# A change to a kernel

A Trainium2 kernel in raw Bass. Each change is traced through the code before it is run; then its result is given, and at the end why.

## The inputs

From the reference program:

~~~python
kernel_name = 'mk_adaln_d2_jaxref_r8_ca90e5'
~~~

The reference program's inputs, by name, type and shape:

~~~text
L0_attn_hidden_states: float32 [8, 256, 128]
L0_attn_Wq: float32 [128, 128]
L0_attn_bq: float32 [128]
L0_attn_Wv: float32 [128, 128]
L0_attn_bv: float32 [128]
L0_attn_anomaly_matrix: float32 [128, 128]
L0_ffn_router_w: float32 [128, 8]
L0_ffn_router_b: float32 [8]
L0_ffn_sw1: float32 [128, 256]
L0_ffn_sb1: float32 [256]
L0_ffn_sw2: float32 [256, 128]
L0_ffn_sb2: float32 [128]
L0_ffn_rw1: float32 [8, 128, 256]
L0_ffn_rb1: float32 [8, 256]
L0_ffn_rw2: float32 [8, 256, 128]
L0_ffn_rb2: float32 [8, 128]
L0_c: float32 [8, 128]
L0_wmod: float32 [128, 768]
L1_attn_Wq: float32 [128, 128]
L1_attn_bq: float32 [128]
L1_attn_Wk: float32 [128, 128]
L1_attn_bk: float32 [128]
L1_attn_Wv: float32 [128, 128]
L1_attn_bv: float32 [128]
L1_attn_temperature: float32 [16, 1, 1]
L1_ffn_gate_w: float32 [8, 128]
L1_ffn_w_gate: float32 [8, 128, 176]
L1_ffn_w_up: float32 [8, 128, 176]
L1_ffn_w_down: float32 [8, 176, 128]
L1_ffn_sw_gate: float32 [128, 176]
L1_ffn_sw_up: float32 [128, 176]
L1_ffn_sw_down: float32 [176, 128]
L1_ffn_shared_gate_w: float32 [1, 128]
L1_c: float32 [8, 128]
L1_wmod: float32 [128, 768]
~~~

## The kernel

This version passes the check below. Parts that the changes do not touch are left out, as marked.

~~~python
from contextlib import ExitStack
import concourse.bass as bass
from concourse import mybir
D = 128
B, S = 8, 256
TOK = B * S
NT = TOK // D
TPB = S // D
NP = B // 2
TPP = NT // NP
PT = TOK // NP
E = 8
# ... lines 13 to 17 left out
FP = C1 * D
HEADS, DH = 16, 8
HPG = 4
NG = B * HEADS // HPG
# ... lines 22 to 29 left out
def two_block_adaln(nc, a, out, scratch):
# ... lines 31 to 33 left out
    with ExitStack() as ctx:
        def sb(name, shape, dt=fp32):
            return ctx.enter_context(nc.sbuf_tensor(name, shape, dt))
        def sem(name):
            return ctx.enter_context(nc.semaphore(name))
# ... lines 39 to 45 left out
        with ExitStack() as early:
            def sb_early(name, shape, dt=fp32):
                return early.enter_context(nc.sbuf_tensor(name, shape, dt))
            PR = sb_early("PR", [128, NT, S])
            PRT = sb_early("PRT", [128, B, TPB, S])
# ... lines 51 to 54 left out
            mrow0 = sb_early("mrow0", [128, B, D])
# ... lines 56 to 66 left out
        with ExitStack() as first:
            stage0 = first.enter_context(nc.sbuf_tensor("stage0", [128, 2 * STEPS0 * D], fp32))
# ... lines 69 to 84 left out
        WH = sb("WH", [128, 3 * FP], fp32r)
        WL = sb("WL", [128, 3 * FP], fp32r)
        wmod = sb("wmod", [128, 2, 6 * D])
        act_out = wmod[:, :, :].rearrange("p l n -> p (l n)").rearrange("p (r n) -> p r n", r=3)
        cT = sb("cT", [128, 2, B]); scT = sb("scT", [128, 2, B])
        G = sb("G", [128, GR, PT])
        mrow1 = sb("mrow1", [128, B, D])
        mcol = sb("mcol", [128, 2, 6, B])
        gtmc = sb("gtmc", [128, 2, B])
# ... lines 94 to 98 left out
        nm0 = sb("nm0", [128, NT]); warm = sb("warm", [128, 1]); gr = sb("gr", [B, 2 * D]); grt = sb("grt", [B, 2 * D]); Z0 = sb("Z0", [128, NT])
# ... lines 100 to 114 left out
        P = ctx.enter_context(nc.psum_tensor("P", [128, 8, PT], fp32))
        names = ["ld_c", "ld_i", "ld_mod0", "ld_mod1", "ld_b", "ld_w0", "ld_v0", "ld_up0", "ld_down0", "ld_w1", "ld_r1", "silu_done",
                 "mod_ps", "mod_sb", "mod_done", "gates_ready", "gate_ps", "gate_sb", "rows_ready", "rows_out", "wt_clear",
# ... lines 118 to 121 left out
                 "w0_high", "w0_low", "zeroed", "stage_loaded", "w1_high", "w1_low",
# ... lines 123 to 134 left out
        ao_out = [sem(f"ao_out{b}") for b in range(B)]
        ao_in = [sem(f"ao_in{b}") for b in range(B)]
# ... lines 137 to 145 left out
        def half(p):
            return slice(TPP * (p % 2), TPP * (p % 2) + TPP)
        def summed(n):
            return min(n, NP) * STEPS0 + max(n - NP, 0) * C1
        def cols(p):
            return slice(PT * p, PT * p + PT)
        def block0(i):
            return (i + E * C0) % STEPS0
        def experts_of(n):
            i = n % C1
            rows = range(i * D, i * D + D)
            return sorted({min(r // H1, E) for r in rows})
        def gate_loads(q):
            return 1 if q < NP * E else len(experts_of(q - NP * E))
        def gates_loaded(q):
            return 16 * sum(gate_loads(m) for m in range(q % GR, q + 1, GR))
        def gates_used(q):
            return C0 * (q + 1) if q < NP * E else NP * E * C0 + q - NP * E + 1
        N_LD = {"ld_c": 3, "ld_i": 1, "ld_mod0": 1, "ld_mod1": 1, "ld_b": 7, "ld_w0": 3, "ld_v0": 2, "ld_up0": 2, "ld_down0": 2, "ld_w1": 6, "ld_r1": 2}
        @block.sync
        def _(sp):
            def load(dst, src, name):
                sp.dma_start(dst, src).then_inc(s[name], 16)
            def load_x(p):
                sp.dma_start(X[:, TPP * p:TPP * p + TPP, :],
                             a["x"].rearrange("(t p) d -> p t d", p=128)[:, TPP * p:TPP * p + TPP, :]
                             ).then_inc(ld_x[p], 16)
            load_x(0)
            load(cT[:, 0, :], a["c0T"], "ld_c")
            load(cT[:, 1, :], a["c1T"], "ld_c")
# ... lines 176 to 194 stand in the diff
            load(b1v[:, :], a["L1_attn_bv"].partition_broadcast(128), "ld_b")
            load(iota[:, :], a["iota"].partition_broadcast(128), "ld_b")
            load(rb0[:, :], a["L0_ffn_router_b"].partition_broadcast(128), "ld_b")
            load(ub0[:, :, :], a["ub0T"].rearrange("p (e c) -> p e c", c=C0), "ld_b")
            load(sb2[:, :], per_partition(a["L0_ffn_sb2"], 1), "ld_b")
            sp.wait_ge(s["pool_const"], 4)
            load(db0[0:E, :], a["L0_ffn_rb2"], "ld_b")
            sp.wait_ge(s["rows_ready"], 1)
            sp.dma_start(scratch["gr"].rearrange("l b d -> b l d"), gr[:, :].rearrange("b (l d) -> b l d", l=2)
                         ).then_inc(s["rows_out"], 16)
            sp.wait_ge(s["rows_out"], 16)
            for l, dst in ((0, mrow0), (1, mrow1)):
                sp.dma_start(dst[:, :, :].rearrange("p b d -> p (b d)"),
                             scratch["gr"][l].rearrange("b d -> (b d)").partition_broadcast(D)).then_inc(mrow_in[l], 16)
            load(w1q[:, :], a["L1_attn_Wq"], "ld_w1")
            load(w1vk[:, 0:D], a["L1_attn_Wv"], "ld_w1")
            load(w1vk[:, D:2 * D], a["L1_attn_Wk"], "ld_w1")
            load(b1q[:, :], per_partition(a["L1_attn_bq"], 1), "ld_w1")
            load(b1k, a["L1_attn_bk"].partition_broadcast(128), "ld_w1")
            load(temp[:, :], a["tempT"], "ld_w1")
            load(rw1[:, 0:E], a["gate_wT"], "ld_r1")
            load(rw1[:, E:E + 1], a["shared_gateT"], "ld_r1")
            def load_experts_1(w):
                sp.wait_ge(s["zeroed"], w + 1)
                if w < 2:
                    routed, shared = (("L1_ffn_w_gate", "L1_ffn_sw_gate"), ("L1_ffn_w_up", "L1_ffn_sw_up"))[w]
# ... lines 221 to 312 left out
            attention_out(B - 4)
            attention_out(B - 3)
# ... lines 315 to 317 left out
            attention_out(B - 2)
            attention_out(B - 1)
# ... lines 320 to 324 left out
                    gates_store(NP + p)
                gate_load(NP * E + n)
                if p >= 1 and i == 12:
                    store_rows(p - 1)
            store_rows(NP - 1)
            sp.wait_ge(stored, 16 * NP)
        @block.gpsimd
        def _(pool):
            nc.gpsimd.memset(ones[:, :], 1.0).then_inc(s["pool_const"], 1)
            nc.gpsimd.memset(mhalf[:, :], -0.5).then_inc(s["pool_const"], 1)
            nc.gpsimd.memset(phalf[:, :], 0.5).then_inc(s["pool_const"], 1)
            nc.gpsimd.memset(db0[:, :], 0.0).then_inc(s["pool_const"], 1)
            nc.gpsimd.memset(WT[:, :, :], 0.0).then_inc(s["wt_clear"], 1)
            pool.wait_ge(s["pool_const"], 4)
            def root(k, p):
                pool.wait_ge(s[f"ve_ready{k}"], p + 1)
                ts = slice(TPP * p, TPP * p + TPP)
                nc.gpsimd.tensor_tensor(rstd[:, k, ts], ve[:, k, ts], mhalf[:, 0:TPP], ALU.pow
                                        ).then_inc(s[f"rstd_ready{k}"], 1)
            def norm(p):
                pool.wait_ge(s["ss_ready"], p + 1)
                ts = slice(TPP * p, TPP * p + TPP)
                nc.gpsimd.tensor_tensor(nrm[:, ts], ss[:, ts], phalf[:, 0:TPP], ALU.pow
                                        ).then_inc(s["nrm_ready"], 1)
            def add_attention0(b):
                pool.wait_ge(s["c0_read"], b + 1)
# ... lines 351 to 361 stand in the diff
                nc.gpsimd.tensor_tensor(XL[:, p % 2, :], XT[:, cols(p)], XH[:, p % 2, :].bitcast(fp32), ALU.subtract
                                        ).then_inc(s["xl_ready"], 1)
            root(0, 0)
            root(0, 1)
            norm(0)
# ... lines 367 to 384 stand in the diff
            low_input(0, 0)
            for b in range(4, B):
                add_attention0(b)
            def low_part(u, source):
                pool.wait_ge(s["high_ready"], u + 1)
                if u >= 3:
                    pool.wait_ge(s["down_done"], u - 2)
                nc.gpsimd.tensor_tensor(hidl[:, u % 3, :], source, hidh[:, u % 3, :].bitcast(fp32), ALU.subtract
                                        ).then_inc(s["low_ready"], 1)
            for u in range(NP * STEPS0):
                p, i = divmod(u, STEPS0)
                low_part(u, act_out[:, u % 3, :] if i < C0 else hidf0[:, u % 4, :])
                if p + 1 < NP and i == 4:
                    low_input(0, p + 1)
                if p >= 1 and i == 8:
                    root(2, p - 1)
                if p + 2 < NP and i == 6:
                    root(1, p + 2)
            def clear(w):
                if w == 0:
                    pool.wait_ge(s["down_done"], summed(NP))
                    pool.wait_ge(s["low_ready"], NP * STEPS0)
                else:
                    pool.wait_ge(s["w1_low"], 4 * w)
                if w < 2:
                    nc.gpsimd.memset(stage1[:, F1:FP], 0.0).then_inc(s["zeroed"], 1)
                else:
                    nc.gpsimd.memset(stage1[:, FP - D:FP], 0.0).then_inc(s["zeroed"], 1)
            def split(w, q):
                pool.wait_ge(s["stage_loaded"], 16 * (2, 4, 7)[w])
                c = slice(q * FP // 4, (q + 1) * FP // 4)
                d = slice(w * FP + q * FP // 4, w * FP + (q + 1) * FP // 4)
                nc.gpsimd.tensor_copy(WH[:, d], stage1[:, c]).then_inc(s["w1_high"], 1)
                pool.wait_ge(s["w1_high"], 4 * w + q + 1)
                nc.gpsimd.tensor_tensor(WL[:, d], stage1[:, c], WH[:, d].bitcast(fp32), ALU.subtract
# ... lines 420 to 432 left out
            def attention_residual(b):
                ts = slice(TPB * b, TPB * b + TPB)
# ... lines 435 to 470 left out
        def _(dve):
# ... lines 472 to 483 left out
            def pair(p):
                return slice(TPP * p, TPP * p + TPP)
# ... lines 486 to 501 left out
            def ln_apply(k, p, half=None):
# ... lines 503 to 505 left out
                for t in {None: tiles(p), 0: tiles(p)[0:2], 1: tiles(p)[2:4]}[half]:
                    last = v.tensor_scalar(SC[:, t, :], X[:, t, :], mv[:, k, t, 0:1],
                                           rstd[:, k, t:t + 1], ALU.subtract, ALU.mult)
                if half != 0:
                    last.then_inc(s[f"xn_ready{k}"], 1)
            def router_logits(l, p):
# ... lines 512 to 521 left out
                v.tensor_tensor(ld[:, ts, 0:E], lg[:, ts, 0:E],
                                nmr[:, ts].unsqueeze(2).broadcast_to([128, TPP, E]), ALU.subtract
# ... lines 524 to 561 left out
                bank = (bank_y0, bank_y1)[l][p]
                for h in range(2):
                    b = 2 * p + h
                    last = v.tensor_scalar(yT[:, n % 2, h * S:(h + 1) * S], P[:, bank, h * S:(h + 1) * S],
                                           sb2[:, :] if l == 0 else 0.0, mcol[:, l, 5, b:b + 1], ALU.add, ALU.mult)
                last.then_inc(s["y_sb"], 1)
            def add_experts(l, p):
                n = NP * l + p
                dve.wait_ge(s["z_ps"], n + 1)
                v.tensor_tensor(X[:, pair(p), :], X[:, pair(p), :],
                                P[:, MISC, :].rearrange("p (t d) -> p t d", d=D), ALU.add
                                ).then_inc(s["z_read"], 1)
                dve.wait_ge(s["z_read"], n + 1)
            def kv(*ts):
                for t in ts:
                    n = t // 2
                    dve.wait_ge(s["kv_ps"], n + 1)
                    if t >= KVR:
                        dve.wait_ge(kv_out[t % KVR], 16 * (t // KVR))
                    ps = P[:, bank_kv(n), (t % 2) * 2 * D:(t % 2) * 2 * D + 2 * D]
                    v.tensor_tensor(kvf[:, t % 2, 0, :], ps[:, 0:D], b1v[:, :], ALU.add)
                    link(v.scalar_tensor_tensor(out=kvf[:, t % 2, 1, :], in0=ps[:, D:2 * D],
                                                scalar=temp[:, t % 2:t % 2 + 1], in1=b1kt[:, t % 2, :],
                                                op0=ALU.mult, op1=ALU.add))
                    link(v.tensor_copy(kvs[:, t % KVR, 0:4:2, :], kvf[:, t % 2, :, :]))
                    v.tensor_tensor(kvs[:, t % KVR, 1:4:2, :], kvf[:, t % 2, :, :],
                                    kvs[:, t % KVR, 0:4:2, :].bitcast(fp32), ALU.subtract
# ... lines 589 to 597 stand in the diff
                    last = v.tensor_scalar(mcol[:, l, m, :], mcol[:, l, m, :], 1.0, None, ALU.add)
                last.then_inc(s["mod_done"], 1)
                if k >= 1:
                    guard(mcol[:, l, 5, :], mcol[:, l, 5, :], gtmc[:, 0, :]).then_inc(s["gates_ready"], 1)
# ... lines 602 to 608 stand in the diff
                dve.wait_ge(s["ss_ps"], p + 1)
                v.tensor_copy(ss[:, pair(p)], P[:, bank_ss[p], 0:TPP]).then_inc(s["ss_ready"], 1)
            def norms(p):
                dve.wait_ge(s["nrm_ready"], p + 1)
                link(v.tensor_scalar(rn[:, pair(p)], nrm[:, pair(p)], 1e-9, None, ALU.add))
                link(v.reciprocal(rn[:, pair(p)], rn[:, pair(p)]))
                if p >= 2:
                    dve.wait_ge(s["rn_ps"], p - 1)
                v.tensor_tensor(dg[:, p % 2, :, :], ident[:, :].unsqueeze(1).broadcast_to([128, TPP, D]),
                                rn[:, pair(p)].unsqueeze(2).broadcast_to([128, TPP, D]), ALU.mult
                                ).then_inc(s["dg_ready"], 1)
            def unit_input(p):
                dve.wait_ge(s["rn_ps"], p + 1)
                v.tensor_tensor(XT[:, cols(p)], XT[:, cols(p)], P[:, bank_rn[p], :], ALU.mult
                                ).then_inc(s["xt_sb0"], 1)
            def values(p):
                dve.wait_ge(s["v0_ps"], p + 1)
                v.tensor_tensor(V[:, pair(p), :],
                                P[:, bank_v0[p], :].rearrange("p (t d) -> p t d", d=D),
                                b0v[:, :].unsqueeze(1).broadcast_to([128, TPP, D]), ALU.add).then_inc(s["v0_sb"], 1)
            def maxima0(b):
                dve.wait_ge(s["s0_ps"], b + 1)
                ts = slice(TPB * b, TPB * b + TPB)
                v.tensor_reduce(nm0[:, ts], P[:, bank_s0(b), :].rearrange("p (i t) -> p i t", i=TPB),
                                AX.X, ALU.max, negate=True).then_inc(s["nm0_ready"], 1)
            def context0(b):
                dve.wait_ge(s["c0_ps"], b + 1)
                ts = slice(TPB * b, TPB * b + TPB)
                link(v.reciprocal(nz[:, ts], Z0[:, ts]))
                link(v.tensor_tensor(nz[:, ts], nz[:, ts], nrm[:, ts], ALU.mult))
                dve.wait_ge(mrow_in[0], 16)
                if b >= 2:
                    dve.wait_ge(s["x0_ready"], b - 1)
                for i in range(TPB):
                    t = TPB * b + i
                    last = v.scalar_tensor_tensor(out=ctmp[:, b % 2, i, :], in0=P[:, bank_c0(b), i * D:(i + 1) * D],
# ... lines 645 to 650 stand in the diff
            statistics0(0)
            modulation(0)
            ln_apply(0, 0)
            statistics0(1)
            statistics0(2)
            squares_sum(0)
            ln_apply(0, 1)
            norms(0)
            ln_apply(0, 2)
            unit_input(0)
            squares_sum(1)
            statistics0(3)
            norms(1)
            ln_apply(0, 3)
            unit_input(1)
            maxima0(0)
            maxima0(1)
            gate_rows()
# ... lines 669 to 693 stand in the diff
            values(3)
            router_weights(0, 0, 0)
            router_weights(0, 0, 1)
            context0(4)
            maxima0(7)
            router_weights(0, 0, 2)
# ... lines 700 to 707 stand in the diff
                if i >= C0:
                    q = p * E + i // C0 - 1
                    dve.wait_ge(gate_in[q % GR], gates_loaded(q))
                    dve.wait_ge(s["act_ready"], u + 1)
                    if u >= 4:
                        dve.wait_ge(s["low_ready"], u - 3)
                    v.tensor_tensor(hidf0[:, u % 4, :], P[:, bank_up(u), :], G[:, q % GR, :],
                                    ALU.mult).then_inc(s["bc_read"], 1)
                if p + 1 < NP:
                    if i == 4:
                        router_logits(0, p + 1)
                    if i in (7, 9, 10):
                        router_weights(0, p + 1, (7, 9, 10).index(i))
                if p + 2 < NP:
                    if i in (1, 4):
                        ln_stats(1, p + 2, i // 4)
                    if i in (15, 16):
                        ln_apply(1, p + 2, i - 15)
                if p >= 1:
                    if i == 3:
                        gate_experts(0, p - 1)
                    if i == 5:
                        add_experts(0, p - 1)
                    if i in (6, 8):
                        ln_stats(2, p - 1, i // 2 - 3)
                    if i in (10, 11):
                        ln_apply(2, p - 1, i - 10)
                    if i == 17 and p == 1:
                        dve.wait_ge(s["ld_w1"], 16 * N_LD["ld_w1"])
# ... lines 737 to 831 left out
        def _(act):
            sc = nc.scalar
            act.wait_ge(s["ld_c"], 16 * N_LD["ld_c"])
            sc.activation(scT[:, :, :], cT[:, :, :], ACT.Silu).then_inc(s["silu_done"], 1)
# ... lines 836 to 848 left out
            def high_weights(n):
                c = slice(4 * D * n, 4 * D * n + 4 * D)
                sc.activation(WH[:, c], stage0[:, c], ACT.Copy).then_inc(s["w0_high"], 1)
# ... lines 852 to 854 left out
            def anomaly_queries(p):
                act.wait_ge(s["tq_ps"], p + 1)
                sc.activation(tqT[:, cols(p)], P[:, bank_tq[p], :], ACT.Copy, scale=D ** -0.5).then_inc(s["tq_sb"], 1)
# ... lines 858 to 873 left out
            def weights_out(l, p):
                n, n9 = NP * l + p, E + l
                act.wait_ge(s["wt_clear"], 1)
                act.wait_ge(s["wt_ps"], n + 1)
                sc.activation(WT[0:n9, p % 2, :], P[0:n9, MISC, :], ACT.Copy).then_inc(s["wt_sb"], 1)
            def numerators(b):
                act.wait_ge(s["nm0_ready"], b + 1)
                for i in range(TPB):
                    t = TPB * b + i
                    sc.activation(PR[:, t, :], P[:, bank_s0(b), i * S:(i + 1) * S], ACT.Exp,
                                  bias=nm0[:, t:t + 1], accum_out=Z0[:, t:t + 1]).then_inc(s["p0_ready"], 1)
            def numerators_back(b):
                act.wait_ge(s["pt_ps"], b + 1)
                sc.activation(PRT[:, b, :, :], P[:, bank_pt(b), :].rearrange("p (j q) -> p j q", j=TPB),
                              ACT.Copy).then_inc(s["pt_sb"], 1)
            modulate0(0)
            squares(0)
            modulate0(1)
            squares(1)
            act.wait_ge(s["ld_w0"], 16 * N_LD["ld_w0"])
            queries0(0)
            anomaly_queries(0)
            numerators(0)
            queries0(1)
            modulate0(2)
            numerators_back(0)
# ... lines 900 to 926 stand in the diff
            anomaly_queries(3)
            modulate(1, 0)
            numerators(6)
# ... lines 930 to 939 stand in the diff
            def high_part(u, source):
                if u >= 3:
                    act.wait_ge(s["down_done"], u - 2)
                sc.activation(hidh[:, u % 3, :], source, ACT.Copy).then_inc(s["high_ready"], 1)
            act.wait_ge(s["ld_b"], 16 * N_LD["ld_b"])
            act.wait_ge(s["ld_w1"], 16 * N_LD["ld_w1"])
            def high0(u):
                p, i = divmod(u, STEPS0)
                if i >= C0:
                    act.wait_ge(s["bc_read"], p * E * C0 + i - C0 + 1)
                    high_part(u, hidf0[:, u % 4, :])
                else:
                    act.wait_ge(s["act_ready"], u + 1)
                    high_part(u, act_out[:, u % 3, :])
            for u in range(NP * STEPS0):
                p, i = divmod(u, STEPS0)
                act.wait_ge(s["up_ps"], u + 1)
                e, c = divmod(block0(i), C0)
                if i < C0 and p >= 1:
                    act.wait_ge(s["low_ready"], (p - 1) * STEPS0 + C0)
                sc.activation(act_out[:, u % 3, :] if i < C0 else P[:, bank_up(u), :], P[:, bank_up(u), :], ACT.Gelu,
                              bias=ub0[:, e, c:c + 1]).then_inc(s["act_ready"], 1)
                if u >= 1:
                    high0(u - 1)
                if p + 1 < NP:
                    if i == 2:
# ... lines 966 to 1012 left out
                    act.wait_ge(s["low_ready"], base)
                sc.activation(act_out[:, n % 3, :], P[:, bank_g(n), :], ACT.Silu).then_inc(s["gact_ready"], 1)
                if n >= 1:
                    high1(n - 1)
                if n == 2:
                    weights_out(1, 1)
                if p in (1, 2):
                    if i == 2:
                        modulate(3, p + 1)
                    if i == 3:
                        high_input(1, p + 1)
                    if i == 5:
                        router_exp(1, p + 1)
                    if i == 11:
                        weights_out(1, p + 1)
            high1(NP * C1 - 1)
        @block.tensor
        def _(pe):
            mm = nc.tensor.matmul
            reader = {}
            def claim(bank, who, value):
                if bank in reader:
                    pe.wait_ge(*reader[bank])
                reader[bank] = (s[who], value)
            def split_mm(bank, w, m, xh, xl, start, stop):
                mm(P[:, bank, :], WH[:, w:w + m], xh, start=start, stop=False)
                mm(P[:, bank, :], WL[:, w:w + m], xh, start=False, stop=False)
# ... lines 1040 to 1050 stand in the diff
                       start=True, stop=True)
            def transpose_tokens(k, p, bank):
                pe.wait_ge(s[f"xn_ready{k}"], p + 1)
                claim(bank, f"xt_sb{k}", p + 1)
                for i, t in enumerate(tiles(p)):
                    last = nc.tensor.transpose(P[:, bank, i * D:(i + 1) * D], SC[:, t, :], ident[:, :])
                last.then_inc(s[f"xt_ps{k}"], 1)
            def transpose0(p):
# ... lines 1059 to 1067 stand in the diff
                pe.wait_ge(s["pool_const"], 3)
                pe.wait_ge(s["hh_ready"], 2 * p + 2)
                claim(bank_ss[p], "ss_ready", p + 1)
                for i, t in enumerate(tiles(p)):
                    last = mm(P[:, bank_ss[p], i:i + 1], HH[:, t * D:(t + 1) * D], ones[:, 0:1], start=True, stop=True)
                last.then_inc(s["ss_ps"], 1)
            def norms(p):
                pe.wait_ge(s["dg_ready"], p + 1)
                claim(bank_rn[p], "xt_sb0", p + 1)
                mm(P[:, bank_rn[p], :], ones[:, :], dg[:, p % 2, :, :].rearrange("p t d -> p (t d)"),
                   start=True, stop=True).then_inc(s["rn_ps"], 1)
            def project_q0(p):
                pe.wait_ge(s["xt_sb0"], p + 1)
                claim(bank_q0[p], "q0_sb", p + 1)
                mm(P[:, bank_q0[p], :], w0q[:, :], XT[:, cols(p)], start=True, stop=True).then_inc(s["q0_ps"], 1)
            def project_v0(p):
                claim(bank_v0[p], "v0_sb", p + 1)
                for i, t in enumerate(tiles(p)):
                    last = mm(P[:, bank_v0[p], i * D:(i + 1) * D], XT[:, t * D:(t + 1) * D], w0v[:, :],
                              start=True, stop=True)
                last.then_inc(s["v0_ps"], 1)
            def anomaly_queries(p):
                pe.wait_ge(s["q0_sb"], p + 1)
                claim(bank_tq[p], "tq_sb", p + 1)
                mm(P[:, bank_tq[p], :], w0a[:, :], qT[:, cols(p)], start=True, stop=True).then_inc(s["tq_ps"], 1)
            def scores0(b):
                pe.wait_ge(s["tq_sb"], b // 2 + 1)
                claim(bank_s0(b), "p0_ready", TPB * (b + 1))
                for i in range(TPB):
                    t = TPB * b + i
                    last = mm(P[:, bank_s0(b), i * S:(i + 1) * S], qT[:, t * D:(t + 1) * D],
                              tqT[:, b * S:(b + 1) * S], start=True, stop=True)
                last.then_inc(s["s0_ps"], 1)
            def transpose_numerators(b):
                pe.wait_ge(s["p0_ready"], TPB * (b + 1))
                claim(bank_pt(b), "pt_sb", b + 1)
# ... lines 1104 to 1108 left out
            def context0(b):
                pe.wait_ge(s["pt_sb"], b + 1)
                pe.wait_ge(s["v0_sb"], b // 2 + 1)
                claim(bank_c0(b), "c0_read", b + 1)
                for i in range(TPB):
                    for j in range(TPB):
                        last = mm(P[:, bank_c0(b), i * D:(i + 1) * D], PRT[:, b, j, i * D:(i + 1) * D],
                                  V[:, TPB * b + j, :], start=(j == 0), stop=(j == TPB - 1))
                last.then_inc(s["c0_ps"], 1)
            def route(l, p):
                n, n9, k = NP * l + p, E + l, (1, 3)[l]
                pe.wait_ge(s[f"xt_sb{k}"], p + 1)
                claim(MISC, "rd_ready", n + 1)
                for i, t in enumerate(tiles(p)):
                    last = mm(P[:, MISC, i * n9:(i + 1) * n9], XT[:, t * D:(t + 1) * D],
                              (rw0, rw1)[l][:, :], start=True, stop=True)
                last.then_inc(s["r_ps"], 1)
            def weights_back(l, p):
                n, n9 = NP * l + p, E + l
                pe.wait_ge(s["w_ready"], n + 1)
                claim(MISC, "wt_sb", n + 1)
                for i, t in enumerate(tiles(p)):
                    last = nc.tensor.transpose(P[0:n9, MISC, i * D:(i + 1) * D],
                                               W[:, TPP * (p % 2) + i, 0:n9], ident[:, :])
                last.then_inc(s["wt_ps"], 1)
            def tokens_back(l, p):
                n = NP * l + p
                pe.wait_ge(s["y_sb"], n + 1)
                claim(MISC, "z_read", n + 1)
                for i in range(TPP):
                    last = nc.tensor.transpose(P[:, MISC, i * D:(i + 1) * D], yT[:, n % 2, i * D:(i + 1) * D],
                                               ident[:, :])
                last.then_inc(s["z_ps"], 1)
            def project_q(p):
                pe.wait_ge(s["xt_sb2"], p + 1)
                claim(MISC, "q1_sb", p + 1)
                mm(P[:, MISC, :], w1q[:, :], XT[:, cols(p)], start=True, stop=True).then_inc(s["q1_ps"], 1)
            def project_kv(n):
                claim(bank_kv(n), "kvs_ready", 2 * n + 2)
                for i in range(2):
                    t = 2 * n + i
                    last = mm(P[:, bank_kv(n), i * 2 * D:(i + 1) * 2 * D], XT[:, t * D:(t + 1) * D],
                              w1vk[:, :], start=True, stop=True)
                last.then_inc(s["kv_ps"], 1)
            pe.wait_ge(s["pool_const"], 1)
            warm_up(18)
            pe.wait_ge(s["silu_done"], 1)
            modulation(0)
            warm_up(10)
            pe.wait_ge(s["ld_i"], 16 * N_LD["ld_i"])
# ... lines 1159 to 1167 stand in the diff
            project_q0(0)
            pe.wait_ge(s["ld_v0"], 16 * N_LD["ld_v0"])
            project_v0(0)
            anomaly_queries(0)
            norms(1)
            scores0(0)
# ... lines 1174 to 1181 stand in the diff
            squares_sum(2)
            transpose0(3)
# ... lines 1184 to 1201 stand in the diff
            scores0(5)
            project_q0(3)
            transpose_numerators(4)
            context0(3)
            anomaly_queries(3)
            transpose_tokens(1, 0, MISC)
            scores0(6)
            pe.wait_ge(s["ld_b"], 16 * N_LD["ld_b"])
            route(0, 0)
            project_v0(3)
            transpose_numerators(5)
            context0(4)
            scores0(7)
            transpose_numerators(6)
            context0(5)
            weights_back(0, 0)
            transpose_numerators(7)
            context0(6)
            context0(7)
            pe.wait_ge(s["w0_low"], -(-STEPS0 // 4))
            pe.wait_ge(s["ld_b"], 16 * N_LD["ld_b"])
            pe.wait_ge(s["ld_w1"], 16 * N_LD["ld_w1"])
            def down0(u):
                p, i = divmod(u, STEPS0)
                if u == 0:
                    pe.wait_ge(s["w0_low"], 2 * STEPS0 // 4)
                if i == 0:
                    claim(bank_y0[p], "y_sb", p + 1)
# ... lines 1230 to 1234 left out
                if i == C0:
                    pe.wait_ge(s["wt_sb"], p + 1)
                    mm(P[:, bank_y0[p], :], db0[:, :], WT[:, p % 2, :], start=False, stop=False)
            for u in range(NP * STEPS0):
# ... lines 1239 to 1241 left out
                if i < C0:
                    claim(bank_up(u), "act_ready", u + 1)
                else:
                    claim(bank_up(u), "bc_read", p * E * C0 + i - C0 + 1)
# ... lines 1246 to 1267 left out
            def scores(g, half):
# ... lines 1269 to 1271 left out
                for j in (2 * half, 2 * half + 1):
                    claim(bank_s1(g, j), "e1_ready", HPG * g + j + 1)
                    for h in range(2):
                        last = mm(P[:, bank_s1(g, j), h * S:(h + 1) * S],
# ... lines 1276 to 1278 left out
            def context(g, h):
                if h == 0:
                    claim(BANK_C1, "o1_ready", g + 1)
                    pe.wait_ge(s["qs_ready"], g + 1)
                for j in range(HPG):
                    last = mm(P[32 * j:32 * j + 32, BANK_C1, 0:S],
# ... lines 1285 to 1295 left out
            for g in range(NG):
# ... lines 1297 to 1309 left out
                if g == 9:
                    pe.wait_ge(s["ld_r1"], 16 * N_LD["ld_r1"])
# ... lines 1312 to 1322 left out
            def gate_up(n):
# ... lines 1324 to 1326 left out
                claim(bank_u(n), "bc_read", NP * E * C0 + n + 1)
                split_mm(bank_u(n), FP + i * D, D, XH[:, p % 2, :], XL[:, p % 2, :], True, True).then_inc(s["u_ps"], 1)
                claim(bank_g(n), "gact_ready", n + 1)
# ... lines 1330 to 1334 left out
            def down1(n):
                p, i = divmod(n, C1)
                u = base + n
                if i == 0:
                    claim(bank_y1[p], "y_sb", NP + p + 1)
                pe.wait_ge(s["high_ready"], u + 1)
                pe.wait_ge(s["low_ready"], u + 1)
                last = split_mm(bank_y1[p], 2 * FP + i * D, D, hidh[:, u % 3, :], hidl[:, u % 3, :],
                                i == 0, i == C1 - 1)
                last.then_inc(s["down_done"], 1)
            for n in range(NP * C1):
                p, i = divmod(n, C1)
                if n >= 1:
                    gate_up(n)
                if n >= LAG:
                    down1(n - LAG)
                if n == 2:
                    weights_back(1, 1)
                if p in (1, 2):
                    if i == 2:
                        transpose_tokens(3, p + 1, MISC)
                    if i == 4:
                        route(1, p + 1)
                    if i == 11:
                        weights_back(1, p + 1)
                if p >= 1 and i == 7:
                    tokens_back(1, p - 1)
            for n in range(NP * C1 - LAG, NP * C1):
                down1(n)
# ... lines 1364 to 1375 stand in the diff
bank_y0 = [5, 6, 5, 6]
bank_y1 = [5, 4, 5, 4]
def bank_up(u):
    return u % 4
def bank_kv(n):
    return 4 if n < 2 * NP - 3 else MISC
def bank_s0(b):
    return b % 2
def bank_pt(b):
    return 2 + b % 2
def bank_c0(b):
    return 4 + b % 2
def bank_s1(g, j):
    return 2 * ((2 * g + j // 2) % 3) + j % 2
def bank_g(n):
    return n % 2
def bank_u(n):
    return (2, 6, 3)[n % 3]
_NAMED = ["L0_wmod", "L1_wmod", "L0_attn_anomaly_matrix", "L0_attn_bq", "L0_attn_bv",
          "L0_ffn_router_w", "L0_ffn_router_b", "L0_ffn_sw1", "L0_ffn_sw2", "L0_ffn_sb2",
          "L0_ffn_rw1", "L0_ffn_rw2", "L0_ffn_rb2", "L1_attn_Wq", "L1_attn_Wk", "L1_attn_Wv",
          "L1_attn_bq", "L1_attn_bk", "L1_attn_bv", "L1_ffn_w_gate", "L1_ffn_w_up",
          "L1_ffn_w_down", "L1_ffn_sw_gate", "L1_ffn_sw_up", "L1_ffn_sw_down"]
def kernel(**inputs):
    import numpy as np
    import concourse.bacc as bacc
# ... lines 1402 to 1421 left out
    scratch = {"kv": nc.dram_tensor("kv_parts", (4, TOK, D), mybir.dt.float32, kind="Internal").ap(),
               "gr": nc.dram_tensor("gate_cols", (2, B, D), mybir.dt.float32, kind="Internal").ap(),
               "gw": nc.dram_tensor("gate_rows", (2 * NP, E + 1, PT), mybir.dt.float32, kind="Internal").ap(),
               "ao": nc.dram_tensor("attention_rows", (TOK, D), mybir.dt.float32, kind="Internal").ap()}
    two_block_adaln(nc, aps, out, scratch)
    r = run(nc, [{f"in_{n}": v for n, v in arrays.items()}], core_ids=[0])
    return r.results[0]["out"].reshape(B, S, D)
~~~

## The check

Each version is built for the chip and then run in the instruction-level simulator with its race detector on. The run must end, and the outputs must be finite and agree with the reference within bounds. A version can fail by a data race, a semaphore race, a deadlock, NaN or inf, wrong values, a read of memory that it has not written, or a refusal by the build. The simulator fills memory that was never written with NaN and refuses most reads of bytes that still belong to an earlier tile. The race detector takes semaphore waits and drains, with what follows from them, as order. Queue order serves between TensorE's matmuls and transposes, except in the row-tile case below; on another engine it does not order a compute instruction's write after an earlier compute instruction's read, whatever the distance. It also counts as data races, when nothing orders them, two engines on one PSUM bank and 32-partition quadrant, reads included; two matmuls from different row tiles of one tiling mode into one bank and quadrant; and two Pool instructions in which different Q7 cores both read or both write the same 16 partitions, the cores being counted from each operand's start partition. A wait on an engine's compute instruction covers its earlier compute instructions. Most reads of SBUF or PSUM bytes last written under another tensor's name are refused, padding included.

## Change 1, to the kernel above

~~~diff
--- before.py
+++ after.py
@@ -176,19 +176,19 @@
             load(wmod[:, 0, 0:2 * D], a["L0_wmod"][:, 0:2 * D], "ld_c")
             load(ident[:, :], a["ident"], "ld_i")
             load_x(1)
+            load_x(2)
             load(w0q[:, :], a["WqT0"], "ld_w0")
             load(b0q[:, :], per_partition(a["L0_attn_bq"], 1), "ld_w0")
             load(w0a[:, :], a["L0_attn_anomaly_matrix"], "ld_w0")
-            load_x(2)
+            load(wmod[:, 0, 2 * D:6 * D], a["L0_wmod"][:, 2 * D:6 * D], "ld_mod0")
             load(w0v[:, :], a["WvT0"], "ld_v0")
             load(b0v[:, :], a["L0_attn_bv"].partition_broadcast(128), "ld_v0")
             load_x(3)
-            load(wmod[:, 0, 2 * D:6 * D], a["L0_wmod"][:, 2 * D:6 * D], "ld_mod0")
+            load(wmod[:, 1, :], a["L1_wmod"], "ld_mod1")
             ups = stage0[:, 0:STEPS0 * D].rearrange("p (e h) -> p e h", e=E + 1)
             downs = stage0[:, STEPS0 * D:].rearrange("p (e c d) -> p e c d", e=E + 1, c=C0)
             load(ups[:, 0:E, :], a["L0_ffn_rw1"].rearrange("e d h -> d e h"), "ld_up0")
             load(ups[:, E, :], a["L0_ffn_sw1"], "ld_up0")
-            load(wmod[:, 1, :], a["L1_wmod"], "ld_mod1")
             load(downs[:, 0:E, :, :], a["L0_ffn_rw2"].rearrange("e (c p) d -> p e c d", p=128), "ld_down0")
             load(downs[:, E, :, :], a["L0_ffn_sw2"].rearrange("(c p) d -> p c d", p=128), "ld_down0")
             load(rw0[:, :], a["L0_ffn_router_w"], "ld_b")
@@ -351,11 +351,6 @@
                 ts = slice(TPB * b, TPB * b + TPB)
                 nc.gpsimd.tensor_tensor(X[:, ts, :], X[:, ts, :], ctmp[:, b % 2, :, :], ALU.add
                                         ).then_inc(s["x0_ready"], 1)
-            def low_weights(n):
-                pool.wait_ge(s["w0_high"], n + 1)
-                c = slice(4 * D * n, 4 * D * n + 4 * D)
-                nc.gpsimd.tensor_tensor(WL[:, c], stage0[:, c], WH[:, c].bitcast(fp32), ALU.subtract
-                                        ).then_inc(s["w0_low"], 1)
             def low_input(l, p):
                 n = NP * l + p
                 pool.wait_ge(s["xh_ready"], n + 1)
@@ -367,18 +362,11 @@
             root(0, 2)
             norm(1)
             root(0, 3)
-            low_weights(0)
             norm(2)
-            for n in range(1, 4):
-                low_weights(n)
             norm(3)
             add_attention0(0)
-            for n in range(4, 7):
-                low_weights(n)
             add_attention0(1)
-            low_weights(7)
             root(1, 0)
-            low_weights(8)
             for b in range(2, 4):
                 add_attention0(b)
             root(1, 1)
@@ -589,9 +577,9 @@
                                     ).then_inc(s["kvs_ready"], 1)
             def modulation(k):
                 l, m0, m1 = ((0, 0, 2), (0, 2, 6), (1, 0, 6))[k]
-                dve.wait_ge(s["mod_ps"], k + 1)
+                dve.wait_ge(s["mod_ps"], (1, 3, 3)[k])
                 v.tensor_copy(mcol[:, l, m0:m1, :],
-                              P[:, bank_mod[k], 0:(m1 - m0) * B].rearrange("p (m b) -> p m b", b=B)
+                              P[:, bank_mod[k], mod_at[k]:mod_at[k] + (m1 - m0) * B].rearrange("p (m b) -> p m b", b=B)
                               ).then_inc(s["mod_sb"], 1)
                 dve.wait_ge(s["mod_sb"], k + 1)
                 for m in ((1,), (4,), (1, 4))[k]:
@@ -602,7 +590,7 @@
                     dve.wait_ge(s["gates_ready"], k)
             def gate_rows():
                 dve.wait_ge(s["gate_ps"], 1)
-                v.tensor_copy(gr[:, :], P[0:B, BANK_ROWS, 0:2 * D]).then_inc(s["gate_sb"], 1)
+                v.tensor_copy(gr[:, :], P[0:B, bank_mod[1], ROWS_AT:ROWS_AT + 2 * D]).then_inc(s["gate_sb"], 1)
                 dve.wait_ge(s["gate_sb"], 1)
                 guard(gr[:, :], gr[:, :], grt[:, :]).then_inc(s["rows_ready"], 1)
             def squares_sum(p):
@@ -645,6 +633,11 @@
                                                   scalar=nz[:, t:t + 1], in1=mrow0[:, b, :],
                                                   op0=ALU.mult, op1=ALU.mult)
                 last.then_inc(s["c0_read"], 1)
+            def low_weights(n):
+                dve.wait_ge(s["w0_high"], n + 1)
+                c = slice(4 * D * n, 4 * D * n + 4 * D)
+                v.tensor_tensor(WL[:, c], stage0[:, c], WH[:, c].bitcast(fp32), ALU.subtract
+                                ).then_inc(s["w0_low"], 1)
             def statistics0(p):
                 dve.wait_ge(ld_x[p], 16)
                 ln_stats(0, p)
@@ -669,25 +662,31 @@
             dve.wait_ge(s["ld_v0"], 16 * N_LD["ld_v0"])
             values(0)
             squares_sum(2)
+            modulation(1)
+            modulation(2)
+            values(1)
             norms(2)
             maxima0(2)
-            values(1)
+            unit_input(2)
             context0(0)
-            unit_input(2)
-            modulation(1)
             squares_sum(3)
+            low_weights(0)
             maxima0(3)
             norms(3)
             context0(1)
-            modulation(2)
+            low_weights(1)
             maxima0(4)
             unit_input(3)
             ln_stats(1, 0)
+            low_weights(2)
             values(2)
             context0(2)
+            low_weights(3)
             maxima0(5)
             ln_apply(1, 0)
+            low_weights(4)
             context0(3)
+            low_weights(5)
             maxima0(6)
             dve.wait_ge(s["ld_b"], 16 * N_LD["ld_b"])
             router_logits(0, 0)
@@ -700,8 +699,11 @@
             ln_stats(1, 1)
             context0(5)
             ln_apply(1, 1)
+            low_weights(6)
             context0(6)
+            low_weights(7)
             context0(7)
+            low_weights(8)
             dve.wait_ge(s["x0_ready"], B)
             for u in range(NP * STEPS0):
                 p, i = divmod(u, STEPS0)
@@ -900,27 +902,24 @@
             squares(2)
             numerators(1)
             anomaly_queries(1)
-            act.wait_ge(s["ld_up0"], 16 * N_LD["ld_up0"])
-            high_weights(0)
             modulate0(3)
             numerators_back(1)
             squares(3)
+            act.wait_ge(s["ld_up0"], 16 * N_LD["ld_up0"])
+            high_weights(0)
             numerators(2)
             high_weights(1)
             high_weights(2)
-            high_weights(3)
             numerators(3)
             queries0(2)
             numerators_back(2)
+            high_weights(3)
+            anomaly_queries(2)
+            numerators(4)
             act.wait_ge(s["ld_down0"], 16 * N_LD["ld_down0"])
             high_weights(4)
-            anomaly_queries(2)
+            numerators_back(3)
             high_weights(5)
-            numerators(4)
-            high_weights(6)
-            numerators_back(3)
-            high_weights(7)
-            high_weights(8)
             numerators(5)
             queries0(3)
             numerators_back(4)
@@ -930,10 +929,13 @@
             router_exp(0, 0)
             numerators_back(5)
             high_input(0, 0)
+            high_weights(6)
             numerators(7)
             numerators_back(6)
+            high_weights(7)
             weights_out(0, 0)
             numerators_back(7)
+            high_weights(8)
             def queries_out(p):
                 act.wait_ge(s["q1_ps"], p + 1)
                 sc.activation(qT[:, cols(p)], P[:, MISC, :], ACT.Identity, bias=b1q[:, :]).then_inc(s["q1_sb"], 1)
@@ -1040,11 +1042,12 @@
                 return mm(P[:, bank, :], WH[:, w:w + m], xl, start=False, stop=stop)
             def modulation(k):
                 l, m0, m1 = ((0, 0, 2), (0, 2, 6), (1, 0, 6))[k]
-                claim(bank_mod[k], "mod_sb", k + 1)
                 for m in range(m0, m1):
-                    last = mm(P[:, bank_mod[k], (m - m0) * B:(m - m0 + 1) * B], wmod[:, l, m * D:(m + 1) * D],
+                    at = mod_at[k] + (m - m0) * B
+                    last = mm(P[:, bank_mod[k], at:at + B], wmod[:, l, m * D:(m + 1) * D],
                               scT[:, l, :], start=True, stop=True)
                 last.then_inc(s["mod_ps"], 1)
+                reader[bank_mod[k]] = (s["mod_sb"], min(2 * k, 2) + 1)
             def warm_up(n):
                 for _ in range(n):
                     mm(P[:, BANK_WARM, 0:2 * D], ones[:, 0:D // 2].bitcast(bf16), ones[:, :].bitcast(bf16),
@@ -1059,9 +1062,9 @@
                 transpose_tokens(0, p, bank_xt0[p])
                 reader[bank_xt0[p]] = (s["hh_ready"], 2 * p + 1)
             def gate_rows():
-                claim(BANK_ROWS, "gate_sb", 1)
                 for l in range(2):
-                    last = mm(P[0:B, BANK_ROWS, l * D:(l + 1) * D], scT[:, l, :], wmod[:, l, 2 * D:3 * D],
+                    at = ROWS_AT + l * D
+                    last = mm(P[0:B, bank_mod[1], at:at + D], scT[:, l, :], wmod[:, l, 2 * D:3 * D],
                               start=True, stop=True)
                 last.then_inc(s["gate_ps"], 1)
             def squares_sum(p):
@@ -1159,9 +1162,10 @@
             transpose0(0)
             warm_up(14)
             squares_sum(0)
-            warm_up(4)
+            pe.wait_ge(s["ld_mod0"], 16 * N_LD["ld_mod0"])
+            modulation(1)
             transpose0(1)
-            warm_up(8)
+            warm_up(5)
             norms(0)
             squares_sum(1)
             pe.wait_ge(s["ld_w0"], 16 * N_LD["ld_w0"])
@@ -1174,8 +1178,8 @@
             transpose0(2)
             project_q0(1)
             scores0(1)
-            pe.wait_ge(s["ld_mod0"], 16 * N_LD["ld_mod0"])
             pe.wait_ge(s["ld_mod1"], 16 * N_LD["ld_mod1"])
+            modulation(2)
             gate_rows()
             transpose_numerators(0)
             anomaly_queries(1)
@@ -1184,18 +1188,16 @@
             project_v0(1)
             transpose_numerators(1)
             scores0(2)
+            norms(2)
             context0(0)
-            norms(2)
-            modulation(1)
             squares_sum(3)
             scores0(3)
             project_q0(2)
             transpose_numerators(2)
             context0(1)
             anomaly_queries(2)
-            modulation(2)
+            norms(3)
             scores0(4)
-            norms(3)
             project_v0(2)
             transpose_numerators(3)
             context0(2)
@@ -1364,12 +1366,13 @@
             tokens_back(1, NP - 1)
 bank_xt0 = [4, 5, 5, 5]
 bank_ss = [2, 1, 2, 6]
-bank_rn = [7, 7, 7, 6]
+bank_rn = [7, 2, 7, 6]
 bank_q0 = [4, 4, 6, 7]
-bank_v0 = [3, 7, 7, 6]
+bank_v0 = [7, 7, 7, 6]
 bank_tq = [6, 6, 7, 6]
 bank_mod = [0, 3, 3]
-BANK_ROWS = 2
+mod_at = [0, 0, 4 * B]
+ROWS_AT = 2 * D
 BANK_WARM = 7
 MISC = 7
 BANK_C1 = 6
~~~

### Trace

1. Hunks in order.
- SP: `load_x(2)`, `ld_mod0` and `ld_mod1` loads move earlier; the counts stay the same.
- Pool: `low_weights` and its nine calls are removed.
- DVE `modulation`: waits become (1, 3, 3) and columns are offset by `mod_at`.
- DVE `gate_rows`: reads bank 3 from column 256.
- DVE: gains `low_weights` (WL, stage0, WH, `w0_high`, `w0_low`).
- DVE order: modulations move earlier, `unit_input(2)` goes before `context0(0)`, and nine `low_weights` calls are interleaved.
- ACT: `high_weights` calls are spread later.
- PE `modulation` and `gate_rows`: `claim` is gone, and a `reader` entry is set by hand.
- PE order: modulation(1) follows squares_sum(0), modulation(2) precedes gate_rows, and norms(2) and norms(3) come earlier.
- Tables: `bank_rn[1]` 7→2, `bank_v0[0]` 3→7, plus `mod_at` and `ROWS_AT`.

2. Loads. `ld_mod0` and `ld_mod1` each still have one load. PE waits `ld_mod0` before modulation(1), and `ld_mod1` before modulation(2) and `gate_rows`. The first 2*D columns of wmod come under `ld_c`. ACT waits all three `ld_c` loads before Silu, and `silu_done` carries that to PE. No semaphore mixes new increments.

3. Bank 3 layout. modulation(1) writes columns 0..31, modulation(2) 32..79, and `gate_rows` 256..511 on partitions 0..7. All fit in 512 columns and none overlap. Every matmul has `start=True, stop=True`. Each clears the bits of its bank, as the Trainium skill's PSUM page states, but clears no data, and no group accumulates there. DVE reads `mod_at[k]:mod_at[k] + (m1 - m0) * B`, which is 0:32 and 32:80, and these match.

4. Can DVE read bank 3 while PE `gate_rows` writes it? DVE modulation(1) waits `mod_ps` 3, which PE reaches before its `gate_rows` matmuls. That wait alone would leave a collision on bank 3, quadrant 0. DVE program order, however, has `gate_rows()` after `maxima0(1)`, and it waits `gate_ps` 1. modulation(1) comes after that and after `squares_sum(2)`. The wait on `gate_ps` covers the row matmuls and everything PE issued before them, so the reads follow every write of this batch.

5. Who next writes bank 3? `transpose_numerators(1)` does, with `bank_pt(1)` = 3. Its claim finds `reader[3] = (mod_sb, min(4, 2) + 1)`, so it waits `mod_sb` 3. That increment is on DVE modulation(2)'s copy, which is later than modulation(1)'s copy and the `gr` copy. Before modulation(1), bank 3 has no user. Bank 0 gets `(mod_sb, 1)`, and `scores0(0)` claims it.

6. Does that wait close a cycle? DVE needs `gate_ps`, `v0_ps` 1, `ss_ps` 3 and `mod_ps` 3 to reach modulation(2)'s copy. PE issues all of these before `transpose_numerators(1)`. The guards of `modulation` are DVE's own. There is no cycle.

7. Bank 2. squares_sum(0) leaves `(ss_ready, 1)`. norms(1) claims it and leaves `(xt_sb0, 2)`. `transpose_numerators(0)` then waits for `unit_input(1)`. That needs `rn_ps` 2, already issued, and DVE does it before `maxima0(0)`. squares_sum(2) waits `pt_sb` 1, and transpose_numerators(2) waits `ss_ready` 3. All waits are supplied by earlier work.

8. Bank 7. The warm_up writes precede norms(0), and no reader exists until then. norms(0) leaves `(xt_sb0, 1)`, and project_v0(0) waits for it. project_v0(1) waits `v0_sb` 1. norms(2) waits `v0_sb` 2, which is DVE `values(1)`; that stands before DVE `norms(2)` and needs `v0_ps` 2, already issued. anomaly_queries(2) waits `xt_sb0` 3, and project_v0(2) waits `tq_sb` 3. The chain is whole.

9. Bank 6 with norms(3) moved. squares_sum(3) waits `tq_sb` 2, project_q0(2) waits `ss_ready` 4, and norms(3) waits `q0_sb` 3. anomaly_queries(3) waits `xt_sb0` 4, and project_v0(3) waits `tq_sb` 4. DVE squares_sum(3) follows DVE context0(0). That needs `c0_ps` 1 (PE context0(0), before squares_sum(3)) and `mrow_in[0]`, fed by `rows_ready` from the much earlier `gate_rows`. It closes.

10. Deadlock between DVE `low_weights` and ACT.
- First: `low_weights(0)` needs `high_weights(0)`, which follows `squares(3)`. ACT needs `pt_ps` 2 and the transposes, already issued.
- n=1: ACT passes numerators(2), needing `nm0_ready` 3, and `maxima0(2)` is earlier on DVE.
- n=3: ACT passes numerators(3) and queries0(2). `maxima0(3)` is earlier, and PE project_q0(2) needs `unit_input(2)`, also earlier.
- n=4: it needs numerators(4), hence `maxima0(4)`, earlier.
- n=5: it needs numerators_back(3), `pt_ps` 4, hence `p0_ready` 8.
- n=6: ACT passes numerators(5) and (6) (`maxima0(5)` and `maxima0(6)` earlier), router_exp(0,0) and numerators_back(5). These depend on router_logits and on PE work fed by earlier DVE steps.
- n=7: it needs numerators(7), and `maxima0(7)` is earlier.
- n=8: it needs weights_out(0,0), and weights_back(0,0) needs only the router weights, earlier.
No trip waits on a later DVE item.

11. PE side of that middle stretch. scores0(4) needs `tq_sb` 3, from ACT anomaly_queries(2) after `high_weights(3)`. That ACT step itself waits only on PE anomaly_queries(2). Both are reachable.

12. Range and legality. Nine chunks of 4*D cover 36*D, both halves of stage0 with STEPS0 = 18. `high_weights(4)` is the first chunk crossing 18*D, and the `ld_down0` wait stands before it. The DVE operands stage0 and WH both start at partition 0, so the Vector page's hang condition on different quadrants does not arise. WL is fp32r, as `kvs` already is from DVE. `w0_low` has a single producer, DVE.

13. Readers of WL. PE waits 5 before the loop, covering 20*D for the up half, and `2 * STEPS0 // 4` = 9 before the first down. Does Pool's later `split` into WL stay ordered? `clear(0)` waits `down_done`, and PE issued downs after `w0_low` 9. `stage_loaded` follows `zeroed`, so the second writer is ordered.

14. Does anything overwrite stage0 earlier than its now later readers? stage0 lives in the `first` stack, and the buffers laid over it are in lines 69 to 84, left out. stage1 use waits for `down_done`. If XH overlays it, `high_weights(6)` after `high_input(0, 0)` would matter, but the printed lines do not show this.

15. Earlier DVE `unit_input(2)`: its `rn_ps` 3 follows dg, nrm, ss and `hh_ready` 6, so ACT's write and squares read of XT columns are done. dg slot reuse waits `rn_ps` p - 1. The mcol writes move earlier only, after `mod_ps` 3.

16. Weighing. No fault is established. The riskiest new access is DVE's read of bank 3 beside PE's row matmuls, closed by `dve.wait_ge(s["gate_ps"], 1)` ahead of it in DVE order. The remaining doubt is the unseen overlay of stage0, which would give a race. The forecast is a pass.

Verdict before the run: it passes the check (chance of passing: 82 in 100).

### Result

The version passed the check. It also gave the right result on a Trainium2 chip.

## Why change 1 passed

A near version failed with a data race:

~~~text
PsumBankConflict: PSUM bank conflict (core 0): DVE READ(P) and the earlier PE WRITE(P) both use PSUM bank 3, partitions 0-31, and nothing orders them: the earlier instruction is PE instruction #94 and engine DVE is only synchronized with PE instructions through #88.
Prior Instruction I-4486 :  PE Matmult out=[dt.float32@P_set+1608:[[4096, 128], [1, 8]]] in=[dt.float32@scT_set+8:[[16, 128], [1, 8]], dt.float32@wmod_set+1408:[[1536, 128], [1, 128]]] start_tensor_calc=True stop_tensor_calc=True tile_size=(128, 128) tile_position=(0, 0)  update:S[mod_ps]++1
[cut]
~~~

From that version to this one:

~~~diff
--- before.py
+++ after.py
@@ -664,4 +664,5 @@
             squares_sum(2)
             modulation(1)
+            modulation(2)
             values(1)
             norms(2)
@@ -674,5 +675,4 @@
             norms(3)
             context0(1)
-            modulation(2)
             low_weights(1)
             maxima0(4)
@@ -1180,6 +1180,6 @@
             scores0(1)
             pe.wait_ge(s["ld_mod1"], 16 * N_LD["ld_mod1"])
+            modulation(2)
             gate_rows()
-            modulation(2)
             transpose_numerators(0)
             anomaly_queries(1)
~~~

The change packs `modulation(1)`, `modulation(2)` and the gate rows into PSUM bank 3. It could most easily break where DVE reads that bank while PE still writes it. The skill's PSUM page counts a collision by bank and quadrant, so separate columns do not help.

Here PE issues `modulation(2)` before `gate_rows()`. DVE's first read of bank 3 follows `dve.wait_ge(s["gate_ps"], 1)`, and a wait on an engine's compute instruction covers its earlier compute instructions. All writes of the batch are therefore done. The next writer, `transpose_numerators(1)`, waits for `mod_sb` 3 through `reader`, after the last DVE copy.

The near version issued `gate_rows()` first. Its message names a write at 1608 = 3·512 + 72 with wmod offset 1408 = 768 + 640. That is the sixth and last matmul of `modulation(2)`, #94. Synchronization through #88 fits the last row matmul, six earlier. The DVE read is not named; likely it is the `gr` copy, since both modulation copies wait for `mod_ps` 3.

By the code (not run to that point), the near version also had a cycle. `transpose_numerators(1)` waits for `mod_sb` 3, while DVE reached `modulation(2)` only after `context0(0)` and `context0(1)`, which need later PE work. Moving the DVE call ahead of `values(1)` removes it.

The trace in hindsight. The forecast was right. Step 4 decided it: `gate_ps` covers the row matmuls "and everything PE issued before them", which holds because `modulation(2)` now precedes `gate_rows()`. Step 6 closed the other real risk, the cycle through `mod_sb` 3. The recounts hold: columns 0..31, 32..79 and 256..511; nine chunks making 36*D; waits of 5 and 9 on `w0_low`. Step 14 rested on left-out lines, the overlay on stage0 with `high_weights(6)` after `high_input(0, 0)`; the pass settles that doubt for the checker, and the chip run gave the right result.

To carry over. When several matmul groups are packed into one PSUM bank, check that the first reader's wait covers the last matmul issued to that bank before the reads end, not only its own columns. Check too that the semaphore guarding the bank's next writer is raised without needing later work of that writer's engine.
